# A change to a kernel

A Trainium2 kernel in raw Bass. Each change is traced through the code before it is run; then its result is given, and at the end why.

## The inputs

From the reference program:

~~~python
kernel_name = 'mk_adaln_ffn_d1_seqx_r2_54912a'
_drawn_inputs = setup_inputs
def setup_inputs(seed: int=0):
    np.random.seed(seed)
    _w = jnp.asarray
    def _rec_inputs():
        import jax
        import jax.numpy as jnp
        _rk = jax.random.key(seed)
        x = -7.109e-05 + 0.9999 * jax.random.normal(jax.random.fold_in(_rk, 1), (8, 512, 512), jnp.float32)
        _lenS = 512 - jax.random.randint(jax.random.fold_in(_rk, 7), (8,), 0, max(1, 512 // 4) + 1, jnp.int32)
        _lenS2 = 512 - jax.random.randint(jax.random.fold_in(_rk, 8), (8,), 0, max(1, 512 // 4) + 1, jnp.int32)
        cond_512 = 0.0061147 + 1.02565 * jax.random.normal(jax.random.fold_in(_rk, 11), (8, 256), jnp.float32)
        return (x, cond_512)
    x, cond_512 = _rec_inputs()
    def _L0_cond_setup():
        import jax, jax.numpy as jnp
        import numpy as np
        W_DIM = 256
        CLAMP = 256.0
        key = jax.random.key(seed)
        ks = jax.random.split(key, 6)
        B, L, C = (8, 4096, 512)
        return {'x': jax.random.normal(ks[0], (B, L, C), dtype=jnp.float32), 'w': jax.random.normal(ks[1], (B, W_DIM), dtype=jnp.float32), 'weight': jax.random.normal(ks[2], (C, C), dtype=jnp.float32), 'bias': jax.random.normal(ks[3], (C,), dtype=jnp.float32), 'affine_w': jax.random.normal(ks[4], (C, W_DIM), dtype=jnp.float32), 'affine_b': jnp.ones((C,), dtype=jnp.float32)}
    _L0_cond_all = _L0_cond_setup()
    _L0_cond_in = {k: v for k, v in _L0_cond_all.items() if k in ('weight', 'bias', 'affine_w', 'affine_b')}
    del _L0_cond_all
    def _L0_ffn_setup():
        import jax, jax.numpy as jnp
        import numpy as np
        from math import ceil
        CAPACITY_FACTOR = 2.0
        MIN_CAPACITY = 4
        key = jax.random.key(seed)
        ks = jax.random.split(key, 4)
        B, S, D, Di, E = (4, 1024, 512, 2048, 8)
        x = jax.random.normal(ks[0], (B, S, D), dtype=jnp.float32)
        Wr = jax.random.normal(ks[1], (D, E), dtype=jnp.float32) * D ** (-0.5)
        W1 = jax.random.normal(ks[2], (E, D, Di), dtype=jnp.float32) * D ** (-0.5)
        b1 = jnp.zeros((E, Di), dtype=jnp.float32)
        W2 = jax.random.normal(ks[3], (E, Di, D), dtype=jnp.float32) * Di ** (-0.5)
        b2 = jnp.zeros((E, D), dtype=jnp.float32)
        return {'x': x, 'Wr': Wr, 'W1': W1, 'b1': b1, 'W2': W2, 'b2': b2}
    _L0_ffn_all = _L0_ffn_setup()
    _L0_ffn_in = {k: v for k, v in _L0_ffn_all.items() if k in ('Wr', 'W1', 'b1', 'W2', 'b2')}
    del _L0_ffn_all
    return {'x': x, 'cond_512': cond_512, 'L0_cond_weight': _L0_cond_in['weight'], 'L0_cond_bias': _L0_cond_in['bias'], 'L0_cond_affine_w': _L0_cond_in['affine_w'], 'L0_cond_affine_b': _L0_cond_in['affine_b'], 'L0_ffn_Wr': _L0_ffn_in['Wr'], 'L0_ffn_W1': _L0_ffn_in['W1'], 'L0_ffn_b1': _L0_ffn_in['b1'], 'L0_ffn_W2': _L0_ffn_in['W2'], 'L0_ffn_b2': _L0_ffn_in['b2']}
def setup_inputs(seed=0):
    import zlib
    import numpy as np
    out = dict(_drawn_inputs(seed))
    spreads = {'L0_cond_affine_b': (1.0, 0.2), 'L0_ffn_b1': (0.0, 0.272), 'L0_ffn_b2': (0.0, 0.1)}
    factors = {}
    for name, (base, spread) in spreads.items():
        noise = np.random.default_rng([zlib.crc32(name.encode()), seed]).standard_normal(out[name].shape)
        drawn = base * np.exp(spread * noise) if base else spread * noise
        out[name] = jnp.asarray(drawn.astype(out[name].dtype))
    for name, factor in factors.items():
        out[name] = (out[name] * factor).astype(out[name].dtype)
    return out
~~~

## The kernel

This version passes the check below. Parts that the changes do not touch are left out, as marked.

~~~python
import concourse.bass as bass
from concourse import mybir
from contextlib import ExitStack
def adaln_moe_kernel(nc, xT, x, condT, WT, biasT, affWT, affbT, WrT, W1, b1T, W2, b2, out):
    f32 = mybir.dt.float32
    f32r = mybir.dt.float32r
    bf16 = mybir.dt.bfloat16
    i32 = mybir.dt.int32
    u32 = mybir.dt.uint32
    u16 = mybir.dt.uint16
    ALU = mybir.AluOpType
    ACT = mybir.ActivationFunctionType
    AX = mybir.AxisListType
    NB = 8
    NT = 32
    E = 8
# ... lines 17 to 21 left out
    y_d = nc.dram_tensor("y_rows", (NT * 128, 1024), u16, kind="Internal").ap()
    ctx = ExitStack()
    with ctx:
        def sb(name, shape, dt):
            return ctx.enter_context(nc.sbuf_tensor(name, shape, dt))
        def sem(name):
            return ctx.enter_context(nc.semaphore(name))
# ... lines 29 to 31 left out
        XT = sb("XT", [128, 2, 2, 4, 512], f32r)
        HS = sb("HS", [128, 3, 2, 512], f32r)
        HF = sb("HF", [128, 2, 512], f32)
        XR = sb("XR", [128, 4, 1024], u16)
        XU = sb("XU", [128, 4, 8, 128], u16)
        XF = sb("XF", [128, 2, 512], f32)
        YH = sb("YH", [128, 4, 512], f32r)
        YL = sb("YL", [128, 4, 512], f32r)
        OB = sb("OB", [128, 4, 512], f32)
        B2 = sb("B2", [128, 2, 512], f32)
        OH = sb("OH", [128, 2, 8, 128], bf16)
        RH = sb("RH", [128, 5, NT, 8], bf16)
        V = sb("V", [128, 5, NT, 8], bf16)
        HM = sb("HM", [128, NT, 8], bf16)
        S = sb("S", [128, NT, E], f32)
        S2 = sb("S2", [128, 256], f32)
        slo = sb("slo", [128, NT, E], i32)
        shi = sb("shi", [128, NT, E], i32)
        ident = sb("ident", [128, 128], f32)
        io128 = sb("io128", [128, 128], f32)
        BO = sb("BO", [128, 128], bf16)
        TRI = sb("TRI", [128, 128], bf16)
# ... lines 54 to 63 stand in the diff
        wr = sb("wr", [128, 4, E], f32)
        IR = sb("IR", [128, 128], f32r)
        RW = sb("RW", [128, 4, 2 * E], f32r)
        L1 = sb("L1", [2 * E, 512], f32)
        PS = sb("PS", [2 * E, E], f32)
        BOS = sb("BOS", [128, 128], bf16)
        KR = sb("KR", [1, 128], bf16)
        KC = sb("KC", [1, 2], bf16)
        cT = sb("cT", [128, 2, NB], f32)
        sty = sb("sty", [128, 4, NB], f32)
        dco = sb("dco", [128, 4, NB], f32)
        gtab = sb("gtab", [128, 2], f32)
        mx = sb("mx", [128, 4], f32)
        lg = sb("lg", [128, 4, E], f32)
        ex = sb("ex", [128, 4, E], f32)
        sm = sb("sm", [128, 4], f32)
        rs = sb("rs", [128, 4], f32)
        def slot2(s):
# ... lines 82 to 86 left out
        AWT = R[:, 2, :].rearrange("p (k n) -> p k n", k=2)
        SC = OB[:, :, :].rearrange("p c n -> p (c n)")
        sg, se, mg, me, junk = (SC[:, 256 * i:256 * i + 256] for i in range(5))
        S2h = SC[:, 1280:1408].bitcast(bf16)
        sa = YH[:, 0, 0:256]
        sbq = YH[:, 1, 0:256]
# ... lines 93 to 113 left out
        Jm = early([128], i32)
        slo0 = early([NT], i32)
        shi0 = early([NT], i32)
        J8 = early([8], i32)
        TT = early([11, 8], i32)
        C0 = early([8], i32)
        CN = early([8, 8], i32)
        ge0 = early([7, NT], bf16)
        cnt0 = early([7], bf16)
        mge = early([2, NT], bf16)
        sc0 = early([2 * NT], f32)
        sw0 = early([2, NT], f32)
        sl0 = early([NT], i32)
# ... lines 127 to 131 left out
        Jt = sb("Jt", [128, 128], i32)
        BBt = ctx.enter_context(nc.psum_tensor("BBt", [128, 4, 512], f32))
        Pt = ctx.enter_context(nc.psum_tensor("Pt", [128, 4, 512], f32))
        BB = [BBt[:, i, :] for i in range(4)]
        TB, IB = Pt[:, 0, :], Pt[:, 1, :]
        AB = [Pt[:, 2, :], Pt[:, 3, :]]
        YP = [R[:, 4:6, :].rearrange("p s n -> p (s n)").bitcast(u16).rearrange("p (t k n) -> p t k n", t=4, k=8),
              XU[:, :, :, :]]
        def planes(b, h, c):
            return YP[b % 2][:, :, 4 * h + c, :]
        def words(b, c):
            return YT[b % 2][:, c, :].bitcast(u16).rearrange("p (t n h) -> p t n h", t=4, h=2)
        def wt(hl, c):
            return W1S[:, c, hl, :] if c < 3 else W2S[:, 0, hl, :]
        def halves(n):
            return XF[:, n % 2, :].bitcast(u16).rearrange("p (n h) -> p n h", h=2)
        def onehot(e, q):
            if e == 0 and q >= 2:
# ... lines 150 to 156 stand in the diff
        s_wt = [sem(f"s_wt{c}") for c in range(4)]
        s_x0 = [sem(f"s_x0{c}") for c in range(4)]
        s_x = [sem(f"s_x{i}") for i in range(2)]
        s_id = sem("s_id")
        s_cst = sem("s_cst")
        s_sp = sem("s_sp")
        s_sty = sem("s_sty")
        s_wsq = sem("s_wsq")
        s_dp = sem("s_dp")
        s_dvv = sem("s_dvv")
        s_dsq = sem("s_dsq")
        s_dco = sem("s_dco")
        s_wth = sem("s_wth")
        s_wtl = sem("s_wtl")
        s_xmh = sem("s_xmh")
        s_xml = sem("s_xml")
        s_cp = sem("s_cp")
        s_ce = sem("s_ce")
        s_cl = sem("s_cl")
        s_yh = sem("s_yh")
        s_yl = sem("s_yl")
        s_wr = sem("s_wr")
        s_idr = sem("s_idr")
        s_lg = sem("s_lg")
        s_ex = sem("s_ex")
        s_S = sem("s_S")
        s_pu = sem("s_pu")
        s_pl = sem("s_pl")
        s_rt = [sem(f"s_rt{i}") for i in range(4)]
        s_rp = sem("s_rp")
        s_l1 = sem("s_l1")
        s_lt = sem("s_lt")
        s_xt = [sem(f"s_xt{i}") for i in range(4)]
# ... lines 190 to 195 stand in the diff
        s_s2 = sem("s_s2")
        s_cnt = sem("s_cnt")
        s_cnt0 = sem("s_cnt0")
        s_pc0 = sem("s_pc0")
        s_m0 = sem("s_m0")
        s_rk0 = sem("s_rk0")
        s_pc = sem("s_pc")
        s_rr = sem("s_rr")
        s_off = sem("s_off")
        s_slot = sem("s_slot")
        s_slt = sem("s_slt")
        s_V = sem("s_V")
        s_v = sem("s_v")
        s_p = sem("s_p")
        s_R = sem("s_R")
        s_oh = sem("s_oh")
        s_im = sem("s_im")
        s_imc = sem("s_imc")
# ... lines 214 to 233 left out
        def _(eng):
# ... lines 235 to 247 left out
            def load_b2(e):
                eng.dma_start(B2[:, e % 2, :], b2[e:e + 1, :].broadcast_to([128, 512])).then_inc(s_b2[e % 2], 16)
# ... lines 250 to 283 left out
            def transposes(u):
                for t in range(4):
# ... lines 286 to 290 left out
                    eng.dma_start_transpose(XU[:, t, :, :], XR[:, t, :]).then_inc(s_xt[t], 16)
# ... lines 292 to 310 left out
        def _(eng):
            eng.memset(ident[:, :], 0.0).then_inc(s_p, 1)
            eng.wait_ge(s_p, 1)
            eng.affine_select(out=ident[:, :], in_=ident[:, :], compare_op=ALU.not_equal, fill=1.0,
                              base=0, pattern=[[-1, 128]], channel_multiplier=1).then_inc(s_id, 1)
            eng.memset(gtab[:, :], 0.0).then_inc(s_cst, 1)
            eng.iota(io128[:, :], pattern=[[1, 128]], base=0, channel_multiplier=0,
# ... lines 318 to 321 left out
            eng.iota(V[:, 1, :, :], pattern=[[128, NT], [0, 8]], base=0, channel_multiplier=0,
# ... lines 323 to 330 left out
            eng.memset(KR[:, :], 2.0 ** 64).then_inc(s_cst, 1)
            eng.memset(KC[:, 0:1], -float(K)).then_inc(s_cst, 1)
            eng.memset(ones[:, :], 1.0).then_inc(s_cst, 1)
            eng.memset(ON[:, :], 1.0).then_inc(s_cst, 1)
            eng.memset(OS[:, :], 2.0 ** 64).then_inc(s_cst, 1)
            eng.iota(J8[:, :], pattern=[[1, 8]], base=0, channel_multiplier=0).then_inc(s_cst, 1)
            eng.memset(kmag[:, 0, :], 2.0 ** 23).then_inc(s_cst, 1)
            eng.memset(kmag[:, 1, :], -1.0).then_inc(s_cst, 1)
            eng.memset(KC[:, 1:2], 0.5).then_inc(s_cst, 1)
            Sf = S[:, :, :].rearrange("p t e -> p (t e)")
            Vf = [V[:, i, :, :].rearrange("p t e -> p (t e)") for i in range(5)]
            eng.wait_ge(s_S, NB)
            for t in range(4):
                eng.wait_ge(s_rt[t], 16 * (NB - 1))
            eng.tensor_copy(Vf[2], Sf).then_inc(s_p, 1)
            eng.wait_ge(s_p, 4)
            eng.tensor_tensor(sr, Sf, Vf[2], ALU.subtract).then_inc(s_p, 1)
            eng.wait_ge(s_p, 5)
            eng.tensor_copy(Vf[3], sr).then_inc(s_p, 1)
            eng.wait_ge(s_p, 6)
# ... lines 351 to 360 stand in the diff
                    c = 4 * (u % 2) + t
                    if u:
                        eng.wait_ge(s_xt[t], 16 * u)
                    eng.indirect_dma_start(
                        XR[:, t, :], None, y_d[:, :],
                        bass.IndirectOffsetOnAxis(idx[:, u // 2, c:c + 1], 0),
                        bounds_check=NT * 128 - 1, oob_is_err=True).then_inc(s_gat[t], 16)
            def scatter(u):
                if u == 0:
                    eng.wait_ge(s_o0, 16)
                else:
                    eng.wait_ge(s_sc, 64 * u)
                for t in range(4):
                    c = 4 * (u % 2) + t
                    eng.wait_ge(s_ob, 4 * u + t + 1)
                    eng.indirect_dma_start(
                        out[:, :], bass.IndirectOffsetOnAxis(idx[:, u // 2, c:c + 1], 0),
                        OB[:, t, :], None,
                        bounds_check=NT * 128 - 1, oob_is_err=True,
                        compute_op=ALU.add).then_inc(s_sc, 16)
# ... lines 381 to 391 left out
        def _(eng):
# ... lines 393 to 399 left out
            def evac(b, o):
# ... lines 401 to 403 left out
                eng.activation(YT[b % 2][:, o, :], BB[o][:, :], ACT.Identity,
                               scale=dco[:, o, b:b + 1], bias=biasc[:, o:o + 1]).then_inc(s_ce, 1)
            def y_hi(b, c):
# ... lines 407 to 409 left out
                eng.activation(YH[:, c, :], YT[b % 2][:, c, :], ACT.Copy).then_inc(s_yh, 1)
# ... lines 411 to 416 left out
            def l1(b):
# ... lines 418 to 420 left out
                eng.activation(L1[:, :], (TB, IB)[b % 2][0:2 * E, :], ACT.Copy).then_inc(s_l1, 1)
# ... lines 422 to 435 left out
            eng.wait_ge(s_id, 1)
            eng.activation(IR[:, :], ident[:, :], ACT.Copy).then_inc(s_idr, 1)
# ... lines 438 to 482 left out
            def x_upper(u, t):
                n = 4 * u + t
                eng.wait_ge(s_xt[t], 16 * (u + 1))
# ... lines 486 to 504 left out
            for i in range(NBLK):
# ... lines 506 to 514 left out
                eng.activation(HF[:, i % 2, :], AB[i % 2][:, :], ACT.Gelu, bias=bias)
                eng.activation(HS[:, i % 3, 0, :], AB[i % 2][:, :], ACT.Gelu, bias=bias).then_inc(s_g, 1)
# ... lines 517 to 524 left out
        def _(eng):
            chain = [0]
            def link(ins):
                chain[0] += 1
                ins.then_inc(s_v, 1)
                eng.wait_ge(s_v, chain[0])
            eng.wait_ge(s_c["aff"], 48)
            def style(c):
                eng.wait_ge(s_sp, c + 1)
                eng.scalar_tensor_tensor(sty[:, c, :], (TB, IB, *AB)[c][:, 0:8], 1.0 / 16.0,
                                         affb[:, c:c + 1].broadcast_to([128, NB]), ALU.mult, ALU.add).then_inc(s_sty, 1)
# ... lines 536 to 559 left out
            link(eng.tensor_scalar(Jm[:, :], Jt[:, :], 7, None, ALU.bitwise_and))
            link(eng.tensor_scalar(BO[:, :], Jm[:, :], 0.0, None, ALU.is_equal))
            link(eng.scalar_tensor_tensor(TRI[:, :], Jt[:, :], 128.0, BO[:, :], ALU.is_gt, ALU.mult))
            link(eng.tensor_scalar(BOS[:, :], BO[:, :], 2.0 ** 64, None, ALU.mult))
# ... lines 564 to 566 left out
            for m in range(10):
                last = eng.tensor_scalar(TT[:, m, :], J8[:, :], 27 - 3 * m, None, ALU.logical_shift_left)
            link(last)
# ... lines 570 to 573 left out
            eng.tensor_scalar(dv[:, :, :], TB[:, 0:32].rearrange("p (c b) -> p c b", c=4), 1e-8, None,
                              ALU.add).then_inc(s_dvv, 1)
            eng.wait_ge(s_dsq, 1)
            link(eng.reciprocal(dr[:, :, :], dsq[:, :, :]))
            link(eng.tensor_tensor(de[:, :, :], dv[:, :, :], dr[:, :, :], ALU.mult))
            link(eng.tensor_tensor(de[:, :, :], de[:, :, :], dr[:, :, :], ALU.mult))
            link(eng.tensor_scalar(de[:, :, :], de[:, :, :], -0.5, 1.5, ALU.mult, ALU.add))
# ... lines 581 to 585 left out
            def y_lo(b, c):
                eng.wait_ge(s_yh, 4 * b + c + 1)
                eng.tensor_tensor(YL[:, c, :], YT[b % 2][:, c, :], asf(YH[:, c, :]),
# ... lines 589 to 595 left out
            def softmax(q):
                eng.wait_ge(s_lt, q + 1)
                lt = AB[q % 2][:, 0:4 * E].rearrange("p (t e) -> p t e", t=4)
                link(eng.tensor_reduce(mx[:, :], lt, AX.X, ALU.max))
                if q:
                    eng.wait_ge(s_ex, q)
                eng.tensor_tensor(lg[:, :, :], lt, mx[:, :, None].broadcast_to([128, 4, E]),
                                  ALU.subtract).then_inc(s_lg, 1)
                eng.wait_ge(s_ex, q + 1)
                link(eng.tensor_reduce(sm[:, :], ex[:, :, :], AX.X, ALU.add))
                link(eng.reciprocal(rs[:, :], sm[:, :]))
                eng.tensor_tensor(S[:, 4 * q:4 * q + 4, :], ex[:, :, :],
                                  rs[:, :, None].broadcast_to([128, 4, E]), ALU.mult).then_inc(s_S, 1)
# ... lines 609 to 635 left out
            link(eng.tensor_copy(C0[:, :], TT[:, 0, :]))
            for m in range(10):
                link(eng.tensor_tensor(ge0[:, :, :], S0[:, None, :].broadcast_to([128, 7, NT]),
                                       C0f[:, 1:8, None].broadcast_to([128, 7, NT]), ALU.is_ge))
                with nc.allow_low_precision(reason="counts up to 32 are exact"):
                    eng.tensor_reduce(cnt0[:, :], ge0[:, :, :], AX.X, ALU.add).then_inc(s_cnt0, 1)
                eng.tensor_tensor(CN[:, :, :], C0[:, :, None].broadcast_to([128, 8, 8]),
                                  TT[:, m + 1:m + 2, :].broadcast_to([128, 8, 8]), ALU.bitwise_or).then_inc(s_v, 1)
                chain[0] += 1
                eng.wait_ge(s_pc0, m + 1)
                eng.wait_ge(s_v, chain[0])
                link(eng.tensor_tensor(CNf[:, 1:8, :], (IB, AB[0])[m % 2][:, 0:7, None].broadcast_to([128, 7, 8]),
                                       CNf[:, 1:8, :], ALU.min))
                link(eng.tensor_reduce(C0f, CNf.rearrange("p i j -> p j i"), AX.X, ALU.max))
            eng.tensor_scalar(mge[:, 0, :], S0, C0f[:, 0:1], None, ALU.is_gt)
            eng.tensor_scalar(mge[:, 1, :], S0, C0f[:, 0:1], None, ALU.is_equal).then_inc(s_m0, 1)
            eng.wait_ge(s_rk0, 1)
            tot, rk = AB[1][:, 0:2 * NT], AB[1][:, 2 * NT:4 * NT]
            link(eng.tensor_tensor_scan(sc0[:, :], tot, sw0.rearrange("p k t -> p (k t)"), 0.0, ALU.add, ALU.add))
            link(eng.tensor_tensor(sw0[:, :, :].rearrange("p k t -> p (k t)"), sc0[:, :], rk, ALU.add))
# ... lines 656 to 682 stand in the diff
                    eng.tensor_scalar(mg[:, q], S2[:, q], thr, None, ALU.is_gt, ALU.add, accum_out=r1[:, h:h + 1])
                    last = eng.tensor_scalar(me[:, q], S2[:, q], thr, None, ALU.is_equal, ALU.add,
                                             accum_out=r1[:, 2 + h:3 + h])
                last.then_inc(s_rr, 1)
                eng.wait_ge(s_rr, 1)
                for h in range(2):
                    q = slice(128 * h, 128 * h + 128)
                    eng.tensor_tensor_scan(sg[:, q], mg[:, q], mg[:, q], 0.0, ALU.add, ALU.max)
                    last = eng.tensor_tensor_scan(se[:, q], me[:, q], me[:, q], 0.0, ALU.add, ALU.max)
                link(last)
            def offsets():
                eng.wait_ge(s_off, 1)
                for h in range(2):
                    q = slice(128 * h, 128 * h + 128)
                    eng.scalar_tensor_tensor(sa[:, q], sg[:, q], IB[:, h:h + 1], mg[:, q], ALU.add, ALU.mult)
                    eng.scalar_tensor_tensor(sbq[:, q], se[:, q], IB[:, 2 + h:3 + h], me[:, q],
                                             ALU.add, ALU.mult).then_inc(s_slot, 1)
            def slots():
                eng.wait_ge(s_slt, 1)
                bits = TB[:, 0:256].bitcast(i32)
# ... lines 703 to 731 stand in the diff
            def build_oh(e, q):
# ... lines 733 to 749 stand in the diff
            def w1_lo(i):
                eng.wait_ge(s_w1h, i + 1)
                eng.tensor_tensor(W1S[:, i % 3, 1, :], R[:, i % NJ, 0:512], asf(W1S[:, i % 3, 0, :]),
                                  ALU.subtract).then_inc(s_w1l, 1)
            def w2_lo(i):
                eng.wait_ge(s_w2h, i + 1)
                eng.tensor_tensor(W2S[:, i % 3, 1, :], R[:, i % NJ, 512:1024], asf(W2S[:, i % 3, 0, :]),
                                  ALU.subtract).then_inc(s_w2l, 1)
            def x_lower(u, t):
                n = 4 * u + t
                eng.wait_ge(s_xt[t], 16 * (u + 1))
                if n >= 2:
                    eng.wait_ge(s_xh, n - 1)
                    eng.wait_ge(s_xl, n - 1)
                eng.tensor_copy(halves(n)[:, :, 0], XU[:, t, 4:8, :].rearrange("p c n -> p (c n)")).then_inc(s_il, 1)
            def x_lo(u, t):
                n = 4 * u + t
                eng.wait_ge(s_xh, n + 1)
# ... lines 768 to 770 left out
            def evac_add(u):
                e = u // 2
                eng.wait_ge(s_b2[e % 2], 16 * (e // 2 + 1))
                if u:
                    eng.wait_ge(s_sc, 64 * u)
                for t in range(4):
                    if t < 3:
                        eng.wait_ge(s_Bt, 3 * u + t + 1)
                    else:
                        eng.wait_ge(s_B, NJ * (u + 1))
                    eng.tensor_tensor(OB[:, t, :], BB[t][:, :], B2[:, e % 2, :], ALU.add).then_inc(s_ev, 1)
                    if u == NU - 1:
                        evac_mul(u, t)
            def evac_mul(u, t):
                e = u // 2
                eng.wait_ge(s_imc, e + 1)
                c = 4 * (u % 2) + t
                eng.wait_ge(s_ev, 4 * u + t + 1)
                eng.tensor_scalar(OB[:, t, :], OB[:, t, :], G[:, e, c:c + 1], None, ALU.mult).then_inc(s_ob, 1)
            w1_lo(0)
# ... lines 791 to 812 stand in the diff
                if u >= 1 and j == 2 and i < NBLK:
                    for t in range(4):
                        evac_mul(u - 1, t)
                for t in range(4):
                    if u + 1 < NU and j == x_block(u, t) + 1:
                        x_lo(u + 1, t)
                for t in range(4):
# ... lines 820 to 830 stand in the diff
                    if j == 3:
                        build_rhs(e)
                    if j in (3, 5, 7, 9):
                        build_oh(e, (j - 3) // 2)
                    if j == 13:
                        finish_idx(e)
# ... lines 837 to 842 stand in the diff
                    last = mm((TB, IB, *AB)[c][:, 0:8], AWT[:, k, 128 * c:128 * c + 128], cT[:, k, :],
                              start=(k == 0), stop=(k == 1))
                last.then_inc(s_sp, 1)
            def demod(n):
                o, c = n // 4, n % 4
                if n == 0:
                    eng.wait_ge(s_wsq, 1)
                    eng.wait_ge(s_sty, 5)
                mm(TB[:, 8 * o:8 * o + 8], WSQ[:, c, 128 * o:128 * o + 128], sty2[:, c, :],
                   start=(c == 0), stop=(c == 3)).then_inc(s_dp, 1)
            def cond(b, o, cs):
                if b and cs[0] == 0:
                    eng.wait_ge(s_ce, 4 * (b - 1) + o + 1)
                for c in cs:
                    if o == 0:
                        eng.wait_ge(s_xmh, 4 * b + c + 1)
                        eng.wait_ge(s_xml, 4 * b + c + 1)
                    for n, (a, d) in enumerate(((0, 0), (0, 1), (1, 0))):
                        last = mm(BB[o][:, :], wt(a, c)[:, 128 * o:128 * o + 128], XT[:, b % 2, d, c, :],
                                  start=(c == 0 and n == 0), stop=(c == 3 and n == 2))
                if cs[-1] == 3:
                    last.then_inc(s_cp, 1)
            def cond0():
                for c in range(4):
# ... lines 867 to 869 left out
                    for o in range(4):
                        for n, (a, d) in enumerate(((0, 0), (0, 1), (1, 0))):
                            last = mm(BB[o][:, :], wt(a, c)[:, 128 * o:128 * o + 128], XT[:, 0, d, c, :],
# ... lines 873 to 876 left out
                        if c == 3:
                            last.then_inc(s_cp, 1)
            def router(b):
# ... lines 880 to 884 left out
                for c in range(4):
                    eng.wait_ge(s_yh, 4 * b + c + 1)
                    eng.wait_ge(s_yl, 4 * b + c + 1)
                    for n, Y in enumerate((YH, YL)):
                        last = mm((TB, IB)[b % 2][0:2 * E, :], RW[:, c, :], Y[:, c, :],
                                  start=(c == 0 and n == 0), stop=(c == 3 and n == 1))
                last.then_inc(s_rp, 1)
            def router_t(b):
# ... lines 893 to 897 left out
                for t in range(4):
                    last = mm(AB[b % 2][:, E * t:E * t + E], L1[:, 128 * t:128 * t + 128], PS[:, :],
                              start=True, stop=True)
                last.then_inc(s_lt, 1)
# ... lines 902 to 909 left out
            router(NB - 1)
            router_t(NB - 1)
            for m in range(10):
                pc = (IB, AB[0])[m % 2][:, 0:7]
                for i in range(2):
                    mm(pc, KR[:, :], KC[:, i:i + 1].broadcast_to([1, 7]), start=(i == 0), stop=False)
                eng.wait_ge(s_cnt0, m + 1)
                mm(pc, OS[:, :], cnt0[:, :], start=False, stop=True).then_inc(s_pc0, 1)
            eng.wait_ge(s_m0, 1)
            mk = mge[:, :, :].rearrange("p k t -> p (k t)")
            mm(AB[1][:, 0:2 * NT], ON[:, :], mk, start=True, stop=True)
            mm(AB[1][:, 2 * NT:4 * NT], DT[:, :], mk, start=True, stop=True).then_inc(s_rk0, 1)
            def to_rows():
                for h in range(2):
                    last = nc.tensor.transpose(TB[:, 128 * h:128 * h + 128],
                                               S[:, 16 * h:16 * h + 16, :].rearrange("p t e -> p (t e)"),
                                               ident[:, :])
                last.then_inc(s_s2t, 1)
# ... lines 928 to 936 stand in the diff
                eng.wait_ge(s_rr, 1)
                mm(IB[:, 0:4], TRI[:, :], r1[:, 0:4], start=True, stop=False)
                mm(IB[:, 1:4:2], BO[:, :], r1[:, 0:4:2], start=False, stop=False)
                mm(IB[:, 2:4], BO[:, :], r1[:, 0:1].broadcast_to([128, 2]), start=False, stop=False)
                mm(IB[:, 2:4], BO[:, :], r1[:, 1:2].broadcast_to([128, 2]), start=False, stop=True).then_inc(s_off, 1)
            def slots():
                for h in range(2):
                    for n in range(2):
                        mm(TB[:, 128 * h:128 * h + 128], ones[:, :], kmag[:, n, :], start=(n == 0), stop=False)
                    eng.wait_ge(s_slot, h + 1)
                    for n, v in enumerate((sa, sbq)):
# ... lines 948 to 962 stand in the diff
                    eng.wait_ge(s_R, e + 1)
# ... lines 964 to 969 stand in the diff
                              RH[:, :, t, :], start=(t == 0), stop=(t == NT - 1))
                last.then_inc(s_im, 1)
            def A(i):
                u = i // NJ
                if i % NJ == 0:
                    eng.wait_ge(s_xh, 4 * u + 4)
                    eng.wait_ge(s_xl, 4 * u + 4)
                if i >= 2:
                    eng.wait_ge(s_g, i - 1)
                eng.wait_ge(s_w1h, i + 1)
                eng.wait_ge(s_w1l, i + 1)
                for c in range(4):
                    for n, (a, d) in enumerate(((0, 0), (0, 1), (1, 0))):
                        last = mm(AB[i % 2][:, :], W1S[:, i % 3, a, 128 * c:128 * c + 128], XT[:, u % 2, d, c, :],
                                  start=(c == 0 and n == 0), stop=(c == 3 and n == 2))
                last.then_inc(s_A, 1)
            def A_pair(i, t):
                eng.wait_ge(s_xh, t + 2)
# ... lines 988 to 991 left out
                for n, (c, a, d) in enumerate(order):
                    if n == 8:
                        eng.wait_ge(s_xl, t + 2)
                    last = mm(AB[i][:, q], W1S[:, i, a, 128 * c:128 * c + 128], XT[:, 0, d, c, q],
                              start=(n == 0), stop=(n == 11))
                if t == 2:
                    last.then_inc(s_A, 1)
            def B_last():
# ... lines 1000 to 1004 left out
                for t in range(4):
                    for i in (NBLK - 2, NBLK - 1):
                        for n, (a, d) in enumerate(((0, 0), (0, 1), (1, 0))):
                            last = mm(BB[t][:, :], HS[:, i % 3, a, 128 * t:128 * t + 128], W2S[:, i % 3, d, :],
                                      start=False, stop=(i == NBLK - 1 and n == 2))
                    if t < 3:
                        last.then_inc(s_Bt, 1)
                last.then_inc(s_B, 2)
            def B(i):
                u, j = i // NJ, i % NJ
                eng.wait_ge(s_w2h, i + 1)
                eng.wait_ge(s_w2l, i + 1)
                eng.wait_ge(s_g, i + 1)
                eng.wait_ge(s_hl, i + 1)
                for t in range(4):
                    if j == 0 and u:
                        eng.wait_ge(s_ev, 4 * (u - 1) + t + 1)
                    for n, (a, d) in enumerate(((0, 0), (0, 1), (1, 0))):
                        last = mm(BB[t][:, :], HS[:, i % 3, a, 128 * t:128 * t + 128], W2S[:, i % 3, d, :],
                                  start=(j == 0 and n == 0), stop=(j == NJ - 1 and n == 2))
                    if j == NJ - 1 and t < 3:
                        last.then_inc(s_Bt, 1)
                last.then_inc(s_B, 1)
# ... lines 1028 to 1052 stand in the diff
    import numpy as np
    import concourse.bacc as bacc
    from concourse import mybir
    from concourse.bass_utils import run_bass_kernel_spmd
    def chunks(a, n):
        a = np.asarray(a)
        return np.ascontiguousarray(a.reshape(n, 128, -1).transpose(1, 0, 2))
    x = np.asarray(x)
    arrays = {
        "xT": np.ascontiguousarray(x.reshape(8, 512, 4, 128).transpose(0, 3, 2, 1)),
        "x": np.ascontiguousarray(x.reshape(4096, 512)),
        "condT": chunks(np.asarray(cond_512).T, 2),
        "WT": chunks(np.asarray(L0_cond_weight).T, 4),
        "biasT": np.ascontiguousarray(np.asarray(L0_cond_bias).reshape(4, 128).T),
        "affWT": chunks(np.asarray(L0_cond_affine_w).T, 2),
        "affbT": np.ascontiguousarray(np.asarray(L0_cond_affine_b).reshape(4, 128).T),
        "WrT": chunks(L0_ffn_Wr, 4),
        "W1": np.ascontiguousarray(
            np.asarray(L0_ffn_W1).reshape(8, 4, 128, 16, 128).transpose(0, 3, 2, 1, 4)).reshape(8, 16, 128, 512),
# ... lines 1072 to 1082 left out
~~~

## The check

Each version is built for the chip and then run in the instruction-level simulator with its race detector on. The run must end, and the outputs must be finite and agree with the reference within bounds. A version can fail by a data race, a semaphore race, a deadlock, NaN or inf, wrong values, a read of memory that it has not written, or a refusal by the build. The simulator fills memory that was never written with NaN and refuses most reads of bytes that still belong to an earlier tile.

## Change 1, to the kernel above

~~~diff
--- before.py
+++ after.py
@@ -54,10 +54,9 @@
         b1 = sb("b1", [128, E * NJ], f32)
         idx = sb("idx", [128, E, 8], u32)
         G = sb("G", [128, E, 8], f32)
-        cand = sb("cand", [128, 1], i32)
-        clo = sb("clo", [128, 1], i32)
-        chi = sb("chi", [128, 1], i32)
-        cnt = sb("cnt", [128, 1], bf16)
+        cand = sb("cand", [128, 4], i32)
+        cnext = sb("cnext", [128, 4, 4], i32)
+        cnt = sb("cnt", [128, 3], bf16)
         r1 = sb("r1", [128, 4], bf16)
         affb = sb("affb", [128, 4], f32)
         biasc = sb("biasc", [128, 4], f32)
@@ -150,7 +149,7 @@
                 return HF[:, q - 2, :].bitcast(bf16).rearrange("p (k n) -> p k n", k=8)
             return OH[:, q % 2, :, :]
         def x_block(u, t):
-            return 10 + t if u == 1 else 6 + 2 * t
+            return (11, 12, 12, 13)[t] if u == 1 else 6 + 2 * t
         def asf(ap):
             return ap.bitcast(f32)
         s_c = {n: sem(f"s_c_{n}") for n in ("aff", "small", "bias", "b1")}
@@ -190,6 +189,8 @@
         s_it = sem("s_it")
         s_il = sem("s_il")
         s_hm = sem("s_hm")
+        s_sl0 = sem("s_sl0")
+        s_ohp = sem("s_ohp")
         s_yd = [sem(f"s_yd{i}") for i in range(4)]
         s_o0 = sem("s_o0")
         s_s2t = sem("s_s2t")
@@ -351,10 +352,15 @@
             eng.tensor_tensor(sr2, sr, Vf[3], ALU.subtract).then_inc(s_p, 1)
             eng.wait_ge(s_p, 7)
             eng.tensor_copy(Vf[4], sr2).then_inc(s_V, 1)
+            eng.wait_ge(s_sl0, 1)
+            eng.wait_ge(s_V, 1)
+            eng.tensor_tensor(HM[:, :, :], shi0[:, :, None].broadcast_to([128, NT, 8]),
+                              io128[:, None, 0:8].broadcast_to([128, NT, 8]), ALU.is_equal).then_inc(s_hm, 1)
             eng.wait_ge(s_hm, 1)
-            eng.wait_ge(s_V, 1)
             eng.tensor_tensor(RH[:, :, :, :], V[:, :, :, 0:1].broadcast_to([128, 5, NT, 8]),
                               HM[:, None, :, :].broadcast_to([128, 5, NT, 8]), ALU.mult).then_inc(s_R, 1)
+            eng.tensor_tensor(onehot(0, 3)[:, 4:8, :], slo0[:, 28:32, None].broadcast_to([128, 4, 128]),
+                              io128[:, None, :].broadcast_to([128, 4, 128]), ALU.is_equal).then_inc(s_ohp, 1)
             def gather(u):
                 eng.wait_ge(s_idx, u // 2 + 1)
                 for t in range(4):
@@ -656,27 +662,33 @@
             link(eng.tensor_tensor(sw0[:, :, :], sw0[:, :, :], mge[:, :, :], ALU.mult))
             link(eng.scalar_tensor_tensor(sl0[:, :], sw0[:, 0, :], -1.0, sw0[:, 1, :], ALU.add, ALU.add))
             eng.tensor_scalar(slo0[:, :], sl0[:, :], 127, None, ALU.bitwise_and)
-            link(eng.tensor_scalar(shi0[:, :], sl0[:, :], 7, None, ALU.arith_shift_right))
+            eng.tensor_scalar(shi0[:, :], sl0[:, :], 7, None, ALU.arith_shift_right).then_inc(s_sl0, 1)
+            eng.wait_ge(s_sl0, 1)
+            candf, cnextf = cand[:, :].bitcast(f32), cnext[:, :, :].bitcast(f32)
             def prepare():
-                eng.memset(cand[:, :], 1 << 29)
+                for k in range(4):
+                    eng.memset(cand[:, k:k + 1], k << 28)
                 eng.wait_ge(s_s2t, 1)
                 link(eng.tensor_copy(S2[:, :], TB[:, 0:256]))
                 link(eng.tensor_copy(S2h.bitcast(u16), S2[:, :].bitcast(u16)[:, 1::2]))
             def count(n):
-                bit = 29 - n
-                src, dst = (S2h, junk[:, 0:128].bitcast(bf16)) if bit >= 16 else (S2[:, :], junk)
-                eng.tensor_scalar(dst, src, cand[:, :].bitcast(f32), None, ALU.is_ge, ALU.add,
-                                  accum_out=cnt[:, :]).then_inc(s_cnt, 1)
-                half = (1 << (bit - 1)) if bit else 0
-                eng.tensor_scalar(clo[:, :], cand[:, :], 1 << bit, half, ALU.bitwise_xor, ALU.bitwise_or)
-                eng.tensor_scalar(chi[:, :], cand[:, :], half, None, ALU.bitwise_or).then_inc(s_v, 1)
+                step = 1 << (28 - 2 * n)
+                src, dst = (S2h, junk[:, 0:128].bitcast(bf16)) if step >= 1 << 16 else (S2[:, :], junk)
+                for k in range(1, 4):
+                    last = eng.tensor_scalar(dst, src, candf[:, k:k + 1], None, ALU.is_ge, ALU.add,
+                                             accum_out=cnt[:, k - 1:k])
+                last.then_inc(s_cnt, 1)
+                for k in range(4):
+                    last = eng.tensor_scalar(cnext[:, :, k], cand[:, :], k * (step >> 2), None, ALU.bitwise_or)
+                last.then_inc(s_v, 1)
                 chain[0] += 1
             def select(n):
                 eng.wait_ge(s_pc, n + 1)
                 eng.wait_ge(s_v, chain[0])
-                link(eng.tensor_scalar(cand[:, :].bitcast(f32), (IB, TB)[n % 2][:, 0:1], clo[:, :].bitcast(f32),
-                                       chi[:, :].bitcast(f32), ALU.max, ALU.min))
-            thr = cand[:, :].bitcast(f32)
+                link(eng.tensor_tensor(cnextf[:, 1:4, :], (IB, TB)[n % 2][:, 0:3, None].broadcast_to([128, 3, 4]),
+                                       cnextf[:, 1:4, :], ALU.min))
+                link(eng.tensor_reduce(candf, cnextf.rearrange("p i j -> p j i"), AX.X, ALU.max))
+            thr = candf[:, 0:1]
             def ranks():
                 for h in range(2):
                     q = slice(128 * h, 128 * h + 128)
@@ -703,29 +715,21 @@
                 eng.tensor_scalar(slo[:, :, :].rearrange("p t e -> p (t e)"), bits, 127, None, ALU.bitwise_and)
                 link(eng.tensor_scalar(shi[:, :, :].rearrange("p t e -> p (t e)"), bits, 0x7FFFFF, 7,
                                        ALU.bitwise_and, ALU.arith_shift_right))
-            def search_1(i):
+            def search(i):
                 if 2 <= i <= 14:
-                    select(2 * i - 1)
-                    count(2 * i)
+                    select(i - 1)
+                    count(i)
                 if i == 15:
-                    select(29)
+                    select(14)
                     ranks()
                 if i == 16:
+                    offsets()
+                if i == 17:
                     slots()
-            def search_2(i):
-                if 2 <= i <= 14:
-                    select(2 * i)
-                    count(2 * i + 1)
-                if i == 15:
-                    offsets()
             def build_rhs(e):
-                if e:
-                    eng.wait_ge(s_im, 4 * e)
-                hi = shi[:, :, e:e + 1] if e else shi0[:, :, None]
-                eng.tensor_tensor(HM[:, :, :], hi.broadcast_to([128, NT, 8]),
+                eng.wait_ge(s_im, 4 * e)
+                eng.tensor_tensor(HM[:, :, :], shi[:, :, e:e + 1].broadcast_to([128, NT, 8]),
                                   io128[:, None, 0:8].broadcast_to([128, NT, 8]), ALU.is_equal).then_inc(s_hm, 1)
-                if e == 0:
-                    return
                 eng.wait_ge(s_hm, e + 1)
                 eng.tensor_tensor(RH[:, :, :, :], V[:, :, :, e:e + 1].broadcast_to([128, 5, NT, 8]),
                                   HM[:, None, :, :].broadcast_to([128, 5, NT, 8]), ALU.mult).then_inc(s_R, 1)
@@ -733,17 +737,17 @@
                 n = 4 * e + q
                 if n >= 4:
                     eng.wait_ge(s_im, n - 1)
-                eng.tensor_tensor(onehot(e, q),
-                                  (slo[:, 8 * q:8 * q + 8, e:e + 1] if e else
-                                   slo0[:, 8 * q:8 * q + 8, None]).broadcast_to([128, 8, 128]),
-                                  io128[:, None, :].broadcast_to([128, 8, 128]), ALU.is_equal).then_inc(s_oh, 1)
+                k = 4 if (e, q) == (0, 3) else 8
+                eng.tensor_tensor(onehot(e, q)[:, 0:k, :],
+                                  (slo[:, 8 * q:8 * q + k, e:e + 1] if e else
+                                   slo0[:, 8 * q:8 * q + k, None]).broadcast_to([128, k, 128]),
+                                  io128[:, None, :].broadcast_to([128, k, 128]), ALU.is_equal).then_inc(s_oh, 1)
             def finish_idx(e):
                 eng.wait_ge(s_im, 4 * e + 4)
                 v = IB[:, 0:40].rearrange("p (v h) -> p h v", v=5)
                 with nc.allow_low_precision(reason="token numbers below 4096 are exact"):
                     eng.tensor_reduce(idx[:, e, :], v[:, :, 0:2], AX.X, ALU.add).then_inc(s_idx, 1)
                 eng.tensor_reduce(G[:, e, :], v[:, :, 2:5], AX.X, ALU.add).then_inc(s_imc, 1)
-            build_rhs(0)
             for q in range(4):
                 build_oh(0, q)
             finish_idx(0)
@@ -791,22 +795,20 @@
             w1_lo(1)
             prepare()
             count(0)
-            for n in range(1, 4):
-                select(n - 1)
-                count(n)
+            select(0)
+            count(1)
             for t in range(4):
                 x_lower(0, t)
                 x_lo(0, t)
             for i in range(NBLK + 2):
                 if i + 2 < NBLK:
                     w1_lo(i + 2)
-                search_1(i)
                 if i < NBLK:
                     w2_lo(i)
                     eng.wait_ge(s_g, i + 1)
                     eng.tensor_tensor(HS[:, i % 3, 1, :], HF[:, i % 2, :], asf(HS[:, i % 3, 0, :]),
                                       ALU.subtract).then_inc(s_hl, 1)
-                search_2(i)
+                search(i)
                 u, j = i // NJ, i % NJ
                 if u >= 1 and j == 1:
                     evac_add(u - 1)
@@ -820,11 +822,11 @@
                     if u + 1 < NU and j == x_block(u, t):
                         x_lower(u + 1, t)
                 if u == 1:
-                    if j == 0:
+                    if j == 3:
                         build_rhs(1)
-                    if 3 <= j <= 6:
-                        build_oh(1, j - 3)
-                    if j == 8:
+                    if 4 <= j <= 7:
+                        build_oh(1, j - 4)
+                    if j == 9:
                         finish_idx(1)
                 if u % 2 == 0 and 0 < u < NU - 2:
                     e = u // 2 + 1
@@ -837,6 +839,9 @@
         @block.tensor
         def _(eng):
             mm = nc.tensor.matmul
+            eng.wait_ge(s_id, 1)
+            for n in range(7):
+                mm(BB[0][:, 0:128], ident[:, :], ident[:, :], start=True, stop=True)
             eng.wait_ge(s_c["aff"], 48)
             for c in range(4):
                 for k in range(2):
@@ -928,9 +933,9 @@
             def count(n):
                 if n == 0:
                     eng.wait_ge(s_imc, 1)
-                pc = (IB, TB)[n % 2][:, 0:1]
+                pc = (IB, TB)[n % 2][:, 0:3]
                 for i in range(2):
-                    mm(pc, KR[:, :], KC[:, i:i + 1], start=(i == 0), stop=False)
+                    mm(pc, KR[:, :], KC[:, i:i + 1].broadcast_to([1, 3]), start=(i == 0), stop=False)
                 eng.wait_ge(s_cnt, n + 1)
                 mm(pc, BOS[:, :], cnt[:, :], start=False, stop=True).then_inc(s_pc, 1)
             def offsets():
@@ -948,15 +953,12 @@
                         last = mm(TB[:, 128 * h:128 * h + 128], v[:, 128 * h:128 * h + 128], IR[:, :],
                                   start=False, stop=(n == 1))
                 last.then_inc(s_slt, 1)
-            def search_1(i):
-                if 2 <= i <= 14:
-                    count(2 * i)
-                if i == 15:
+            def search(i):
+                if 3 <= i <= 15:
+                    count(i - 1)
+                if i == 16:
                     offsets()
-            def search_2(i):
-                if 2 <= i <= 14:
-                    count(2 * i + 1)
-                if i == 15:
+                if i == 17:
                     slots()
             def lists(e, q):
                 if q == 0:
@@ -964,6 +966,8 @@
                     if e:
                         eng.wait_ge(s_imc, e)
                 eng.wait_ge(s_oh, 4 * e + q + 1)
+                if (e, q) == (0, 3):
+                    eng.wait_ge(s_ohp, 1)
                 for k in range(8):
                     t = 8 * q + k
                     last = mm(IB[:, 0:40].rearrange("p (v h) -> p v h", v=5), onehot(e, q)[:, k, :],
@@ -1028,25 +1032,27 @@
             for q in range(4):
                 lists(0, q)
             to_rows()
-            for n in range(4):
+            for n in range(2):
                 count(n)
+            eng.wait_ge(s_xt[0], 16)
+            for n in range(8):
+                mm(AB[0][:, :], IR[:, :], YH[:, n % 4, :], start=True, stop=True)
             for t in (0, 2):
                 A_pair(0, t)
                 A_pair(1, t)
             for i in range(2, NBLK + 1):
                 if i < NBLK:
                     A(i)
-                search_1(i)
+                search(i)
                 u, j = i // NJ, i % NJ
                 if u % 2 == 0 and 0 < u < NU - 2 and j in (5, 7, 9, 11):
                     lists(u // 2 + 1, (j - 5) // 2)
-                if u == 1 and 4 <= j <= 7:
-                    lists(1, j - 4)
+                if u == 1 and 5 <= j <= 8:
+                    lists(1, j - 5)
                 if i == NBLK:
                     B_last()
                 else:
                     B(i - 2)
-                search_2(i)
 _OUT = (8, 512, 512)
 def kernel(x, cond_512, L0_cond_weight, L0_cond_bias, L0_cond_affine_w, L0_cond_affine_b, L0_ffn_Wr,
            L0_ffn_W1, L0_ffn_b1, L0_ffn_W2, L0_ffn_b2):
~~~

### Trace

1. Hunks in order.
 - Buffers: `cand` [128,4], new `cnext` [128,4,4], `cnt` [128,3]; `clo` and `chi` go.
 - `x_block(1,t)` becomes 11,12,12,13.
 - New semaphores `s_sl0`, `s_ohp`.
 - Pool now builds `HM` for expert 0 and `onehot(0,3)[:,4:8]` (in `HF[:,1]`).
 - DVE: `shi0` increments `s_sl0`; the search takes two bits per round over 15 rounds; `build_rhs(0)` goes; `build_oh(0,3)` covers four of eight; search steps and expert-1 list steps move.
 - PE: seven warm-up matmuls into `BB[0]`, eight into `AB[0]`; `count` widens to three columns of IB/TB; the search and `lists(1,q)` move.

2. Search values. Round 0: `k << 28` for k=0..3, step 2^28. `step = 1 << (28 - 2 * n)` reaches 1 at n=14, so bits 29..0 are covered; softmax values do not exceed 0x3F800000, below 2^30. `cnext[:, i, k] = cand_i | k*(step>>2)`. PSUM holds 2^64·(count−K+0.5): the min keeps row i where the count reaches K, otherwise leaves a large negative. Row 0 is untouched and always valid. The max over i takes the highest valid row, giving the next four candidates in order. At n=14 `step >> 2` is 0, so all four entries equal the threshold, and `thr = candf[:, 0:1]` is it. The bf16 source serves `step >= 1 << 16`, n ≤ 6, where every candidate has zero low halves, so comparing truncated values is exact. Per-row counts are at most 256, exact in bf16. Values agree.

3. Operands. `tensor_tensor` min has one PSUM input and one SBUF input, in place at equal addresses. OR works on i32 with raw immediates. 3<<28 is exact in fp32, so the memset is good. `candf[:, k:k+1]` is a legal fp32 pointer scalar. `KC[:, i:i + 1].broadcast_to([1, 3])` and `cnt` [128,3] both fit `pc` of three columns.

4. DVE ordering inside a round. Does anything read too early? `cand` is written by the reduce under `link`, then read. The ORs end in `s_v`, and `select` waits `s_v >= chain[0]` before touching `cnext`; the min is linked before the reduce. `cnt` of round n overwrites after `select(n-1)` waited `s_pc >= n`, by which PE has read it. Three compares write `junk` in a row with no wait: nothing reads `junk`, and the Trainium skill's VectorE page describes the next op held until the pipe drains for an output hazard, and its PSUM page a strict FIFO queue, so the overwrites keep their order. The first `cand` memsets precede two linked copies on the same queue.

5. PSUM banks of the search. PE `count(n)` issues its KR matmuls before waiting `s_cnt`. Could DVE still be reading that bank? Bank of n was last read by `select(n-2)`, which precedes DVE `count(n-1)`, whose `s_cnt` n was already waited in PE `count(n-1)`. For n=1, TB was read in `prepare`, before `s_cnt` 1. For n=0, IB is guarded by `s_imc` 1. `offsets` writes IB after `s_rr`, which follows `select(14)` on IB. `slots` writes TB; its last reader `select(13)` precedes that too. No conflict.

6. Lockstep of DVE and PE. Before the loops: DVE does counts 0 and 1, PE counts 0 and 1. DVE i=2: `select(1)`, `count(2)`; PE i=3: A(3), `count(2)`; DVE i=3 waits `s_g` 4 from A(3), then `select(2)`. Middle, i=9: DVE `select(8)` needs PE `count(8)` at PE i=9, after A(9), and that needs DVE `count(8)` at i=8. Last: DVE i=15 `select(14)` and `ranks`; PE i=16 `offsets`; DVE i=16 `offsets`; PE i=17 `slots`, waiting `s_slot` 2; DVE i=17 `slots`, then `evac_add(0)`. `evac_add(0)` needs B(15), issued by PE at i=17 after `slots`; B(16) at PE i=18 waits `s_ev`, given at DVE i=17. No cycle. `OB` scratch is consumed by `offsets` before `evac_add(0)` overwrites it: DVE's `slots` has waited `s_slt` 1, which PE gives after `s_slot` 2.

7. Expert 1 lists. DVE: `build_rhs(1)` i=19, `build_oh(1,q)` i=20+q, `finish_idx(1)` i=25. PE: `lists(1,q)` i=21+q. `build_oh(1,3)` at i=23 waits `s_im` 6, which is `lists(1,1)` at PE i=22. `finish_idx` waits `s_im` 8, `lists(1,3)` at PE i=24. `slo` was linked at i=17. IB's last search reader was at i=16, and `lists(1,0)` waits `s_R` 2 from later DVE work. Closed.

8. Pool block. `s_sl0` comes with `shi0`, behind `slo0` on DVE. `io128` was made on Pool itself; DVE consumes the later `J8`, so a `s_cst` wait (left out) precedes `s_sl0`. `HM` is written, `s_hm` 1 waited, then read; Pool is the sole source of the first `s_hm`, and DVE's second follows `s_im` 4, which follows `s_R` 1. `HM` and `RH` reuse by DVE is therefore after Pool. Each core reads its own partitions. Mixed i32/f32 `is_equal` into bf16 sits entirely in SBUF; the Trainium skill lists no bar on it for GPSIMD.

9. Split onehot. DVE writes blocks 0..3, Pool 4..7 (tiles 28..31); PE waits `s_oh` 4 and `s_ohp` 1 before `lists(0,3)`. ACT's Gelu into `HF[:,1]` needs A_pair, behind `lists` on PE. `slo0` comes from `early`, whose backing is left out; `finish_idx(0)` waits `s_im` 4, thus after Pool's read, before later DVE work.

10. PE warm-ups. `ident` is complete at `s_id`. `BB[0]` is then restarted by `cond0`, whose start flags are partly left out. The `AB[0]` warm-up: its last DVE reader was round m=9, before `s_m0`, already waited. `YH` was written by ACT, waited as `s_yh` 32 in `router(7)`; DVE writes `sa` over it only after `s_off`, which PE gives at i=16. `IR` is written by ACT at a line ahead of the main blocks, in FIFO before the last `y_hi`. The output is 512 fp32, one bank; A_pair restarts it. `s_xt[0]` 16 comes from the gather after `finish_idx(0)`, needing nothing later on PE.

11. `x_block` with two tokens at j=12. DVE j=12: `x_lo(2,0)` first, then `x_lower(2,1)` (waits 8) and `x_lower(2,2)` (waits `s_xh` 9 and `s_xl` 9). `s_xl` 9 is the `x_lo(2,0)` just issued; `s_xh` 9 is ACT's split for n=8, which needs `x_lower(2,0)` from j=11. On ACT a cycle would exist only if `x_upper(2,2)` stood before the split of n=8; that loop is left out. DVE itself does not close a cycle.

12. Weighing. No printed line shows a fault. The riskiest new access is PE's read of the Pool-written half of `onehot(0,3)`, closed by `eng.wait_ge(s_ohp, 1)`. Remaining doubt is ACT's hidden order at j=12 and the reuse of the `early` area. A pass is forecast.

Verdict before the run: it passes the check (chance of passing: 81 in 100).

### Result

The version was refused by the build.

~~~text
AssertionError: tensor_tensor on nc.gpsimd: is_equal with in0 dt.int32, in1 dt.float32 and out dt.bfloat16 has no Pool-engine datapath: with a floating-point out the Pool engine runs only pow, or add, subtract and mult on floating-point inputs (neuron-cc: NCC_IBIR766 "the Pool engine only supports pow/add/subtract/mult for float TensorTensor", or NCC_IXCG966 / NCC_IXCG083 when in0 is a 32- or 64-bit integer); use nc.vector.tensor_tensor
  line 1086, in kernel: adaln_moe_kernel(nc, out=out, **args)
  line 311, in adaln_moe_kernel: @block.gpsimd
  line 357, in _: eng.tensor_tensor(HM[:, :, :], shi0[:, :, None].broadcast_to([128, NT, 8]),
~~~

## Trying a fix

The build refuses a Pool `tensor_tensor` with `is_equal`, int32 `in0`, float32 `in1` and bfloat16 output. The operands are `shi0`, `io128` and `HM`. Change 1 moved this compare from `build_rhs(0)` on DVE into the Pool block. Its second new Pool line, which compares `slo0[:, 28:32, None]` with `io128` into `onehot(0, 3)[:, 4:8, :]`, has the same operator and dtypes and would be refused next. A cast alone is no cure: with a floating-point output only pow, add, subtract and mult remain. The repair makes both results on DVE, where the earlier version made them with these operands, and keeps the Pool multiply into `RH` behind `s_hm`. `s_sl0` and `s_ohp` then order nothing across engines, so the old `link` returns and `build_oh(0, 3)` covers eight blocks.

~~~diff
--- before.py
+++ after.py
@@ -190,6 +190,4 @@
         s_il = sem("s_il")
         s_hm = sem("s_hm")
-        s_sl0 = sem("s_sl0")
-        s_ohp = sem("s_ohp")
         s_yd = [sem(f"s_yd{i}") for i in range(4)]
         s_o0 = sem("s_o0")
@@ -353,13 +351,8 @@
             eng.wait_ge(s_p, 7)
             eng.tensor_copy(Vf[4], sr2).then_inc(s_V, 1)
-            eng.wait_ge(s_sl0, 1)
+            eng.wait_ge(s_hm, 1)
             eng.wait_ge(s_V, 1)
-            eng.tensor_tensor(HM[:, :, :], shi0[:, :, None].broadcast_to([128, NT, 8]),
-                              io128[:, None, 0:8].broadcast_to([128, NT, 8]), ALU.is_equal).then_inc(s_hm, 1)
-            eng.wait_ge(s_hm, 1)
             eng.tensor_tensor(RH[:, :, :, :], V[:, :, :, 0:1].broadcast_to([128, 5, NT, 8]),
                               HM[:, None, :, :].broadcast_to([128, 5, NT, 8]), ALU.mult).then_inc(s_R, 1)
-            eng.tensor_tensor(onehot(0, 3)[:, 4:8, :], slo0[:, 28:32, None].broadcast_to([128, 4, 128]),
-                              io128[:, None, :].broadcast_to([128, 4, 128]), ALU.is_equal).then_inc(s_ohp, 1)
             def gather(u):
                 eng.wait_ge(s_idx, u // 2 + 1)
@@ -663,6 +656,5 @@
             link(eng.scalar_tensor_tensor(sl0[:, :], sw0[:, 0, :], -1.0, sw0[:, 1, :], ALU.add, ALU.add))
             eng.tensor_scalar(slo0[:, :], sl0[:, :], 127, None, ALU.bitwise_and)
-            eng.tensor_scalar(shi0[:, :], sl0[:, :], 7, None, ALU.arith_shift_right).then_inc(s_sl0, 1)
-            eng.wait_ge(s_sl0, 1)
+            link(eng.tensor_scalar(shi0[:, :], sl0[:, :], 7, None, ALU.arith_shift_right))
             candf, cnextf = cand[:, :].bitcast(f32), cnext[:, :, :].bitcast(f32)
             def prepare():
@@ -738,9 +730,8 @@
                 if n >= 4:
                     eng.wait_ge(s_im, n - 1)
-                k = 4 if (e, q) == (0, 3) else 8
-                eng.tensor_tensor(onehot(e, q)[:, 0:k, :],
-                                  (slo[:, 8 * q:8 * q + k, e:e + 1] if e else
-                                   slo0[:, 8 * q:8 * q + k, None]).broadcast_to([128, k, 128]),
-                                  io128[:, None, :].broadcast_to([128, k, 128]), ALU.is_equal).then_inc(s_oh, 1)
+                eng.tensor_tensor(onehot(e, q),
+                                  (slo[:, 8 * q:8 * q + 8, e:e + 1] if e else
+                                   slo0[:, 8 * q:8 * q + 8, None]).broadcast_to([128, 8, 128]),
+                                  io128[:, None, :].broadcast_to([128, 8, 128]), ALU.is_equal).then_inc(s_oh, 1)
             def finish_idx(e):
                 eng.wait_ge(s_im, 4 * e + 4)
@@ -749,4 +740,6 @@
                     eng.tensor_reduce(idx[:, e, :], v[:, :, 0:2], AX.X, ALU.add).then_inc(s_idx, 1)
                 eng.tensor_reduce(G[:, e, :], v[:, :, 2:5], AX.X, ALU.add).then_inc(s_imc, 1)
+            eng.tensor_tensor(HM[:, :, :], shi0[:, :, None].broadcast_to([128, NT, 8]),
+                              io128[:, None, 0:8].broadcast_to([128, NT, 8]), ALU.is_equal).then_inc(s_hm, 1)
             for q in range(4):
                 build_oh(0, q)
@@ -967,6 +960,4 @@
                         eng.wait_ge(s_imc, e)
                 eng.wait_ge(s_oh, 4 * e + q + 1)
-                if (e, q) == (0, 3):
-                    eng.wait_ge(s_ohp, 1)
                 for k in range(8):
                     t = 8 * q + k
~~~

Both refused compares run on DVE with the operands and order of the version that passed, and `s_hm` still counts 1 for expert 0 and 2 for expert 1. The two-bit search, the warm-up matmuls and the shifted steps stay and have not yet been run. The remaining risks are the three successive writes of `junk`, the left-out ACT order at j=12, and another build rule; none shows a fault in the printed lines. Chance of passing: 80 in 100.

The patched version failed with a data race.

~~~text
RaceCondition: Single-core race (core 0)
WRITE(OB) without proper synchronization with prior op WRITE(OB) which is DVE instruction #276, but this WRITE is only synchronized with DVE instructions through #275.
Prior Instruction I-5516 : DVE TensorScalarPtr wait:S[s_v]>=81 out=[dt.bfloat16@OB_set+2048:[[4096, 128], [1, 256]], dt.bfloat16@cnt_set:[[3, 128], [1, 1]]] in=[dt.bfloat16@OB_set+2560:[[4096, 128], [1, 256]], dt.float32@cand_set+1:[[4, 128], [1, 1]]] op0=AluOpType.is_ge reverse0=False op1=AluOpType.add reverse1=False apply_transpose=False is_tensor_scalar_addr=False is_scalar_tensor_tensor=False is_tensor_tensor_scan=False negate_second_output=False 
[cut]
~~~

### A second try, on top of the first

The build now accepts the kernel, so the first cause held and its patch closed that fault; another one that it hid now shows. The printed prior instruction is the first compare of a bf16 round in `count`: its scalar is `cand_set+1`, and its output at `OB_set+2048` is `junk`, which starts at float 1024 of `OB`. The message is cut after it. The compare for `k = 2` writes the same `dst` with no wait between, since change 1 put three compares in a round where one stood; its wait covers DVE only through #275, not #276. Trace step 4 took engine order as enough. A repair needs a completion wait before each rewrite. Linking the compares for k=1 and k=2 supplies it without claiming further bytes of `OB`; between rounds, `s_cnt` and `s_pc` already order the writes.

~~~diff
--- before.py
+++ after.py
@@ -670,4 +670,6 @@
                     last = eng.tensor_scalar(dst, src, candf[:, k:k + 1], None, ALU.is_ge, ALU.add,
                                              accum_out=cnt[:, k - 1:k])
+                    if k < 3:
+                        link(last)
                 last.then_inc(s_cnt, 1)
                 for k in range(4):
~~~

Each of the three writes of `junk` now starts after the previous one has completed, and `s_cnt` still rises once a round, with all three columns of `cnt` done. `chain[0]` counts the two extra increments, so `select` waits for the right value. The new ORs write disjoint columns of `cnext`, and `ranks` writes other regions. What remains is the left-out ACT order at j=12 and any later race of the unrun part; no printed line points to one. Chance of passing: 84 in 100.

The patched version passed the check.

The pass confirms both repairs together on the simulator; the patched version was not run on a chip. It cures both faults for the check. Pool gives up its `HM` compare and half of `onehot(0, 3)`, and the compares of a round no longer follow each other without a wait. Forecast 1's "none shows a fault in the printed lines" is false: `count` shows the unwaited rewrites of `junk`. Cause 2's "needs a completion wait" is too strong: three separate destinations would also remove those overlaps within a round.

## Why change 1 failed

The deciding rule comes from the build's message: the operation and the dtypes decide whether Pool can run a `tensor_tensor`, and having every operand in SBUF is not enough. Before the change the vector engine issued both comparisons. Of the work for expert 0 in `build_rhs` and `build_oh`, Pool ran only the `ALU.mult` into `RH`, with float inputs, which that rule allows.

The second fault has its own rule: on the vector engine, a later write of the same bytes needs a wait that covers the earlier write's completion, or an explicit drain between the two. The race detector asks for this even where nothing reads the bytes. Before the change `count` held one compare per round, and `select` waited for `s_pc` before the next `count` wrote `junk` again.

On a chip. The build refuses this version, so no program exists and nothing reaches a chip.

The trace in hindsight. Step 8 met the faulty line and wrote "Mixed i32/f32 `is_equal` into bf16 sits entirely in SBUF". It read the three types correctly, then took the place of the operands as enough and never tested the operation against the engine. Step 3 tested operand legality only for the vector and PE instructions. A hint was printed: every `tensor_tensor` shown in the unchanged Pool block uses `ALU.subtract` or `ALU.mult`, and none compares.

Step 12 repeated the miss: it wrote "No printed line shows a fault" and ranked PE's read of the Pool-written half of `onehot(0,3)` as the riskiest new access, though the Pool instruction that writes that half falls under the same refusal.

Step 4 closed too easily as well, and the run of the first try failed there. It saw the three writes of `junk` "in a row with no wait" and cited the pipeline drain and the queue to order them. The Trainium skill's VectorE page adds that a next op which is not held starts earlier. The build's refusal had hidden this race. The patched version has `link` after the first two compares.

To carry over. When a change moves an elementwise instruction from the vector engine to Pool, check its operation and its input and output dtypes against what Pool supports. A `tensor_tensor` comparison with a floating-point output is refused there, even with every operand in SBUF. When a change repeats a vector-engine instruction that writes a scratch buffer, give each repeat a wait on the one before or a buffer of its own, even if nothing reads the scratch.
